# A change to a kernel

A Trainium2 kernel in raw Bass. Each change is traced through the code before it is run; then its result is given, and at the end why.

## The inputs

From the reference program:

~~~python
kernel_name = 'mk_gps_d1_gnn_r8_794c06'
~~~

The reference program's inputs, by name, type and shape:

~~~text
x: float32 [6250, 256]
src: int32 [100000]
dst: int32 [100000]
edge_attr_16: float32 [100000, 16]
edge_attr_4: float32 [100000, 4]
L0_gnn_W_n: float32 [256, 256]
L0_gnn_attn_l: float32 [8, 32, 4]
L0_gnn_attn_r: float32 [8, 32, 4]
L0_gnn_attn_m: float32 [8, 16, 4]
L0_mix_w_qkv: float32 [1536, 256]
L0_mix_w_out: float32 [256, 512]
L0_mix_b_out: float32 [256]
L0_ffn_router_w: float32 [8, 256]
L0_ffn_w1: float32 [8, 682, 256]
L0_ffn_w2: float32 [8, 256, 682]
L0_ffn_w3: float32 [8, 682, 256]
~~~

## The kernel

This version passes the check below. Parts that the changes do not touch are left out, as marked.

~~~python
from contextlib import ExitStack
import numpy as np
import concourse.bass as bass
from concourse import mybir
P = 128
F32 = mybir.dt.float32
I32 = mybir.dt.int32
ALU = mybir.AluOpType
ACT = mybir.ActivationFunctionType
AX = mybir.AxisListType
ds = bass.ds
NODES, DIM = 6250, 256
EDGES, EPRO, TYPES = 100000, 16, 4
GHEADS, GDIM = 8, 32
MHEADS, MDIM = 8, 64
INNER = MHEADS * MDIM
EXPERTS, HID = 8, 682
# ... lines 18 to 20 left out
NT = 2 * -(-NODES // (2 * P))
NP = NT * P
KC = DIM // P
ET = 7
GROUP = ET * P
NG = 4 * -(-EDGES // (4 * GROUP))
EP = NG * GROUP
NBUF = 4
HT = GHEADS * TYPES
ROW = DIM + HT
AGG = DIM + GHEADS
# ... lines 32 to 37 stand in the diff
    table = nc.dram_tensor("node_table", [NP, ROW], F32).ap()
    er_table = nc.dram_tensor("right_scores", [NP, HT], F32).ap()
    pens_d = nc.dram_tensor("chain_penalties", [NG + 2, 4 * P], F32).ap()
    agg_d = nc.dram_tensor("aggregate", [NP, AGG], F32).ap()
    with ExitStack() as ctx:
        ident = ctx.enter_context(nc.sbuf_tensor("ident", [P, P], F32))
        iota_row = ctx.enter_context(nc.sbuf_tensor("iota_row", [P, P], F32))
        iota_col = ctx.enter_context(nc.sbuf_tensor("iota_col", [P, 1], F32))
        zeros = ctx.enter_context(nc.sbuf_tensor("zeros", [P, 512], F32))
        eps_col = ctx.enter_context(nc.sbuf_tensor("eps_col", [P, 1], F32))
        mix = ctx.enter_context(nc.sbuf_tensor("mix_matrix", [P, KC, DIM], F32))
        constants(nc, ident, iota_row, iota_col, zeros, eps_col)
        project_nodes(nc, x, w_n, w_nT, attn_lr, ident, eps_col, zeros, xnT_d, table, er_table, agg_d)
# ... lines 51 to 57 stand in the diff
        with eng.Fori(1, count) as i:
            body(i)
    return run
def tools(nc, ctx, tag):
    def sb(name, shape, dt=F32):
        return ctx.enter_context(nc.sbuf_tensor(f"{tag}_{name}", shape, dt))
    def ps(name):
        return ctx.enter_context(nc.psum_tensor(f"{tag}_{name}", [P, 512], F32))
    taken = []
    ctx.callback(lambda: (nc.clear_and_free_semaphores(taken), nc.all_engine_barrier()))
    def sem(name):
        taken.append(nc.alloc_semaphore(f"{tag}_{name}"))
        return taken[-1]
    passed = sem("passed")
    def hold(eng):
        eng.sem_inc(passed, 1)
    def sems(name, n=2):
        return [sem(f"{name}{j}") for j in range(n)]
    return sb, ps, sem, sems, hold
def constants(nc, ident, iota_row, iota_col, zeros, eps_col):
    with ExitStack() as ctx:
        sb, ps, sem, sems, hold = tools(nc, ctx, "const")
        row_i, col_i = sb("row_i", [P, P], I32), sb("col_i", [P, 1], I32)
        blank, counted = sem("blank"), sem("counted")
        block = ctx.enter_context(nc.Block())
        @block.gpsimd
        def _(pool):
            pool.memset(zeros[:, :], 0.0)
            pool.memset(eps_col[:, :], EPS)
            pool.memset(ident[:, :], 0.0).then_inc(blank, 1)
            pool.iota(row_i[:, :], [[1, P]], base=0, channel_multiplier=0).then_inc(counted, 1)
            pool.iota(col_i[:, :], [[1, 1]], base=0, channel_multiplier=1).then_inc(counted, 1)
            pool.wait_ge(blank, 1)
            pool.affine_select(out=ident[:, :], in_=ident[:, :], compare_op=ALU.not_equal, fill=1.0,
                               base=0, pattern=[[-1, P]], channel_multiplier=1)
        @block.vector
        def _(dve):
            dve.wait_ge(counted, 2)
            dve.tensor_copy(iota_row[:, :], row_i[:, :])
            dve.tensor_copy(iota_col[:, :], col_i[:, :])
def project_nodes(nc, x, w_n, w_nT, attn_lr, ident, eps_col, zeros, xnT_d, table, er_table, agg_d):
    WID = DIM + 2 * HT
    with ExitStack() as ctx:
        sb, ps, sem, sems, hold = tools(nc, ctx, "proj")
        wn_T, lr = sb("wnT", [P, KC, DIM]), sb("lr", [P, KC, 2 * HT])
        wcat = sb("wcat", [P, KC, WID])
        xt, xn = sb("x", [P, 2, DIM]), sb("xn", [P, 2, DIM])
        stats, mv = sb("stats", [P, 2, 6]), sb("mv", [P, 2, 2])
        sd, rs = sb("sd", [P, 2]), sb("rs", [P, 2])
        xT, proj = sb("xT", [P, 2, KC, P]), sb("proj", [P, 2, WID])
        pT, pP = [ps("T0"), ps("T1")], [ps("P0"), ps("P1")]
        weights_in, scores_folded, wcat_ready = sem("weights_in"), sem("scores_folded"), sem("wcat_ready")
        x_in, stats_ok, mv_ok, sd_ok, rs_ok, xn_ok, turned, xT_ok, projected, proj_ok, stored = (
            sems(n) for n in ("x_in", "stats", "mv", "sd", "rs", "xn", "turned", "xT", "projected", "proj_ok", "stored"))
        cleared = sem("cleared")
        block = ctx.enter_context(nc.Block())
        @block.sync
        def _(sp):
# ... lines 116 to 118 left out
            for t in range(NT):
                sp.dma_start(agg_d[t * P:(t + 1) * P, :], zeros[:, 0:AGG]).then_inc(cleared, 16)
            @turns(sp, NT // 2)
            def _(i):
                for b in range(2):
                    t = 2 * i + b
                    sp.wait_ge(xn_ok[b], i)
                    hold(sp)
                    sp.dma_start(xt[:, b, :], x[ds(t * P, P), :]).then_inc(x_in[b], 16)
            sp.wait_ge(cleared, 16 * NT)
        @block.gpsimd
        def _(pool):
            @turns(pool, NT // 2)
            def _(i):
                for b in range(2):
                    t = 2 * i + b
                    pool.wait_ge(xT_ok[b], i + 1)
                    pool.dma_start(xnT_d[ds(t, 1), :, :].rearrange("o p n -> (o p) n"),
                                   xT[:, b, :, :].rearrange("p k n -> p (k n)")).then_inc(stored[b], 16)
                    pool.wait_ge(proj_ok[b], i + 1)
                    pool.dma_start(table[ds(t * P, P), :], proj[:, b, 0:ROW]).then_inc(stored[b], 16)
                    pool.dma_start(er_table[ds(t * P, P), :], proj[:, b, ROW:WID]).then_inc(stored[b], 16)
            for b in range(2):
                pool.wait_ge(stored[b], 48 * (NT // 2))
# ... lines 143 to 166 left out
        def _(act):
            @turns(act, NT // 2)
            def _(i):
                for b in range(2):
                    t = 2 * i + b
                    act.wait_ge(mv_ok[b], i + 1)
                    act.activation(sd[:, b:b + 1], mv[:, b, 1:2], ACT.Sqrt, bias=eps_col[:, 0:1]).then_inc(sd_ok[b], 1)
                    act.wait_ge(turned[b], i + 1)
                    act.wait_ge(stored[b], 48 * i)
                    act.activation(xT[:, b, :, :].rearrange("p k n -> p (k n)"), pT[b][:, 0:KC * P],
                                   ACT.Copy).then_inc(xT_ok[b], 1)
        @block.tensor
        def _(pe):
            pe.wait_ge(weights_in, 48)
            for m in range(KC):
                for k in range(KC):
                    last = pe.matmul(pP[0][:, m * 2 * HT:(m + 1) * 2 * HT], wn_T[:, k, m * P:(m + 1) * P],
# ... lines 184 to 187 left out
            def _(i):
                for b in range(2):
# ... lines 190 to 192 left out
                    for k in range(KC):
                        last = pe.transpose(pT[b][:, k * P:(k + 1) * P], xn[:, b, k * P:(k + 1) * P], ident[:, :])
# ... lines 195 to 206 left out
        sb, ps, sem, sems, hold = tools(nc, ctx, "mix")
        wkv, wmean = sb("wkv", [P, KC, KV]), sb("wmean", [P, KC * GROUPS])
        wq, wo = sb("wq", [P, PAIRS, DIM]), sb("wo", [P, PAIRS, DIM])
        xT = sb("xT", [P, 2, KC * P])
# ... lines 211 to 221 left out
        block = ctx.enter_context(nc.Block())
        @block.sync
        def _(sp):
            sp.dma_start(wkv[:, :, :], w_kvT.rearrange("(k p) n -> p k n", p=P)).then_inc(weights_in, 16)
            sp.dma_start(wq[:, :, :], w_q.rearrange("(k p) n -> p k n", p=P)).then_inc(weights_in, 16)
            sp.dma_start(wo[:, :, :], w_oT.rearrange("(k p) n -> p k n", p=P)).then_inc(weights_in, 16)
            @turns(sp, NT // 2)
            def _(i):
                for b in range(2):
                    t = 2 * i + b
                    sp.wait_ge(kv_ok[b], i)
                    hold(sp)
                    sp.dma_start(xT[:, b, :], xnT_d[ds(t, 1), :, :].rearrange("o p n -> (o p) n")).then_inc(xT_in[b], 16)
# ... lines 235 to 278 left out
            def _(i):
                for b in range(2):
                    t = 2 * i + b
                    act.wait_ge(kv_ok[b], i + 1)
                    act.wait_ge(var_ok[b], i)
                    for h in range(2):
                        act.activation(sq[:, b, h * INNER:(h + 1) * INNER], pkv[b][h][:, :], ACT.Square).then_inc(sq_ok[b], 1)
                    act.wait_ge(dots_ok[b], i)
                    act.activation(vc[:, b, :], pkv[b][1][:, :], ACT.Copy).then_inc(vc_ok[b], 1)
                    act.wait_ge(var_ok[b], i + 1)
                    act.activation(sd[:, b, :], var[:, b, :], ACT.Sqrt, bias=eps_col[:, 0:1],
                                   scale=1.0 / MDIM).then_inc(sd_ok[b], 1)
# ... lines 291 to 329 left out
def edges(nc, src, dst, dst_first, dst_last, dst_head, dst_tail, dst_before, dst_after, dst_cols, mask, epro, attn_m,
          ident, iota_row, iota_col, zeros, table, er_table, pens_d, agg_d):
    GA = NG + 2
    H, TT = GHEADS, TYPES
    with ExitStack() as ctx:
        sb, ps, sem, sems, hold = tools(nc, ctx, "edge")
# ... lines 336 to 345 left out
        dstb, oht, oh = sb("dstb", [P, 2, GROUP], I32), sb("oht", [P, 2, GROUP]), sb("oh", [P, 2, ET, P])
# ... lines 347 to 357 left out
        pB = ps("B")
# ... lines 359 to 361 left out
        group_in, oht_ok, oh_ok, r_done, z_ok, zm_ok, s_ok, e_ok, f_ok, b_ok, m_ok, tails_up = (
            sems(n) for n in ("group_in", "oht", "oh", "r_done", "z", "zm", "s", "e", "f", "b", "m", "tails_up"))
        seed_ok, rscan_ok, lscan_ok, c_ok, d_ok, cd_up, uc_ok, ud_ok, m2_ok, m3_ok, q_ok, fd_ok, fac_ok, cs_ok = (
            sems(n) for n in ("seed", "rscan", "lscan", "c", "d", "cd_up", "uc", "ud", "m2", "m3", "q", "fd", "fac", "cs"))
        penx_ok, osum_ok, stored, carry_up = (sems(n) for n in ("penx", "osum", "stored", "carry_up"))
# ... lines 367 to 369 left out
        block = ctx.enter_context(nc.Block())
# ... lines 371 to 400 left out
            def _(i):
                for b in range(4):
                    g, c, u = 4 * i + b, b % 2, 2 * i + b // 2
                    w = sp.value_load(dst_first[0:1, ds(g, 1)], min_val=0, max_val=NP - P)
                    sp.wait_ge(osum_ok[c], u + 1)
                    hold(sp)
                    sp.wait_ge(stored[1 - c], 16 * (2 * i + (b + 1) // 2))
                    hold(sp)
                    sp.dma_start(agg_d[ds(w, P), :], osum[:, c, :]).then_inc(stored[c], 16)
                    load(g + 2, c, u + 1)
# ... lines 411 to 417 left out
            def _(i):
                for b in range(4):
                    g = 4 * i + b
                    pool.wait_ge(out_done[b], i)
                    pool.tensor_copy(idx[:, b, :], src_all[:, ds(g, 1), :].rearrange("p o t -> p (o t)")).then_inc(idx_ok[b], 1)
                    pool.wait_ge(idx_ok[b], i + 1)
                    hold(pool)
                    for t in range(ET):
                        pool.indirect_dma_start(G[:, b, t, :], None, table, bass.IndirectOffsetOnAxis(idx[:, b, t:t + 1], 0)
                                                ).then_inc(gathered[b], 16)
        @block.vector
        def _(dve):
            dve.wait_ge(indices_in, 64)
            n = 0
            def then(ins):
                nonlocal n
                n += 1
                ins.then_inc(pre, 1)
                dve.wait_ge(pre, n)
# ... lines 437 to 472 left out
            def _(i):
                for b in range(4):
# ... lines 475 to 531 left out
                    dve.tensor_tensor(cs[:, c, 0:DIM].rearrange("p (h d) -> p h d", h=H), pC[0:1, 0:DIM].rearrange("p (h d) -> p h d", h=H),
                                      fac[:, c, :].rearrange("p (h o) -> p h o", o=1).to_broadcast([1, H, GDIM]), ALU.mult).then_inc(cs_ok[c], 1)
                    dve.tensor_tensor(cs[:, c, DIM:AGG], pC[0:1, DIM:AGG], fac[:, c, :], ALU.mult).then_inc(cs_ok[c], 1)
                    dve.wait_ge(p_ok[b], i + 1)
                    g4 = G[:, b, :, 0:DIM].rearrange("p t (h d) -> p t h d", h=H)
                    dve.tensor_tensor(g4, g4, G[:, b, :, DIM:AGG].rearrange("p t (h o) -> p t h o", o=1)
                                      .to_broadcast([P, ET, H, GDIM]), ALU.mult).then_inc(msg_ok[b], 1)
        @block.scalar
        def _(act):
            act.wait_ge(ready, 1)
            @turns(act, NG // 4)
            def _(i):
                for b in range(4):
                    g, c, u = 4 * i + b, b % 2, 2 * i + b // 2
                    act.wait_ge(b_ok[c], u)
                    for k, a in enumerate((pen_prev, pen_next)):
                        act.activation(penx[:, c, k, :].rearrange("p (h t) -> p h t", h=H), a[:, ds(g, 1), :].to_broadcast([P, H, ET]),
                                       ACT.Copy).then_inc(penx_ok[c], 1)
# ... lines 550 to 558 left out
                    act.wait_ge(stored[c], 16 * u)
                    act.wait_ge(carry_up[c], u + c)
                    act.activation(osum[:, c, :], pO[c][:, 0:AGG], ACT.Copy).then_inc(osum_ok[c], 1)
        @block.tensor
        def _(pe):
            pe.wait_ge(ready, 1)
            pe.wait_ge(small_in, 32)
            def scores(c, u):
# ... lines 567 to 569 left out
                for t in range(ET):
                    o = pR[c][:, t * HT:(t + 1) * HT]
                    pe.matmul(o, ep[:, c, t * P:(t + 1) * P], am[:, :], start=True, stop=False)
                    last = pe.matmul(o, oht[:, c, t * P:(t + 1) * P], erw[:, c, :], start=False, stop=True)
                last.then_inc(r_done[c], 1)
            pe.matmul(pC[0:1, 0:AGG], zeros[:, 0:1], zeros[:, 0:AGG], start=True, stop=True).then_inc(carry_up[1], 1)
            scores(0, 0)
            @turns(pe, NG // 4)
            def _(i):
                for b in range(4):
                    g, c, u = 4 * i + b, b % 2, 2 * i + b // 2
                    ends = [a[:, c, :].rearrange("p (h t) -> p h t", h=H) for a in (f1, b1)]
# ... lines 582 to 586 left out
                    pe.transpose(pA[c][0:H, P:2 * P], ends[1][:, :, 0], ident[:, :]).then_inc(tails_up[c], 1)
# ... lines 588 to 593 left out
                    pe.transpose(pB[:, c * 2 * H + H:c * 2 * H + 2 * H], dd[:, c, :], ident[0:H, 0:H]).then_inc(cd_up[c], 1)
                    scores(1 - c, 2 * i + (b + 1) // 2)
                    pe.wait_ge(msg_ok[b], i + 1)
                    pe.wait_ge(oh_ok[c], u + 1)
                    pe.wait_ge(osum_ok[c], u)
                    for t in range(ET):
                        pe.matmul(pO[c][:, 0:AGG], oh[:, c, t, :], G[:, b, t, 0:AGG], start=(t == 0), stop=False)
                    pe.wait_ge(cs_ok[c], 2 * u + 2)
# ... lines 602 to 616 stand in the diff
        xt, ag, xT = sb("x", [P, 2, DIM]), sb("agg", [P, 2, AGG]), sb("xT", [P, 2, KC * P])
        bias, rw, iota8 = sb("bias", [P, DIM]), sb("rw", [P, KC, E]), sb("iota8", [P, E])
        iota8_i = sb("iota8_i", [P, E], I32)
        den, rden, gr, x2 = sb("den", [P, 2, GHEADS]), sb("rden", [P, 2, GHEADS]), sb("gr", [P, 2, DIM]), sb("x2", [P, 2, DIM])
        xa, xb = sb("xa", [P, 2, DIM]), sb("xb", [P, 2, DIM])
        stats, mv, sd, rs = sb("stats", [P, 2, 6]), sb("mv", [P, 2, 2]), sb("sd", [P, 2]), sb("rs", [P, 2])
        xn, xT2 = sb("xn", [P, 2, DIM]), sb("xT2", [P, 2, KC * P])
        lg, top, nm, pr, sm, rsm = sb("lg", [P, 2, E]), sb("top", [P, 2, E]), sb("nm", [P, 2]), sb("pr", [P, 2, E]), sb("sm", [P, 2]), sb("rsm", [P, 2])
        topi, topf = sb("topi", [P, 2, E], mybir.dt.uint32), sb("topf", [P, 2, E])
        oh = sb("oh", [P, 2, 2, E])
        prn, tp, dn, rdn, gt = sb("prn", [P, 2, E]), sb("tp", [P, 2, E]), sb("dn", [P, 2]), sb("rdn", [P, 2]), sb("gt", [P, 2, E])
        pm, pT, pl = [ps("m0"), ps("m1")], [ps("T0"), ps("T1")], [ps("l0"), ps("l1")]
        const_in, counted, iota_ok = sem("const_in"), sem("counted"), sem("iota_ok")
# ... lines 630 to 636 stand in the diff
            sp.dma_start(bias[:, :], b_out.to_broadcast([P, DIM])).then_inc(const_in, 16)
            sp.dma_start(rw[:, :, :], router.rearrange("(k p) e -> p k e", p=P)).then_inc(const_in, 16)
            @turns(sp, NT // 2)
            def _(i):
                for b in range(2):
                    t = 2 * i + b
                    sp.wait_ge(x2_ok[b], i)
                    hold(sp)
                    sp.dma_start(xt[:, b, :], x[ds(t * P, P), :]).then_inc(tile_in[b], 16)
                    sp.dma_start(ag[:, b, :], agg_d[ds(t * P, P), :]).then_inc(tile_in[b], 16)
                    sp.dma_start(xT[:, b, :], xnT_d[ds(t, 1), :, :].rearrange("o p n -> (o p) n")).then_inc(tile_in[b], 16)
# ... lines 648 to 668 stand in the diff
                for b in range(2):
                    t = 2 * i + b
                    n = 0
                    def then(ins):
                        nonlocal n
                        n += 1
                        ins.then_inc(own[b], 1)
                        dve.wait_ge(own[b], OWN * i + n)
                    col = lambda a: a[:, b:b + 1]
                    dve.wait_ge(tile_in[b], 48 * i + 48)
                    then(dve.tensor_scalar(den[:, b, :], ag[:, b, DIM:AGG], 1e-30, None, ALU.max))
                    then(dve.reciprocal(rden[:, b, :], den[:, b, :]))
                    then(dve.tensor_tensor(gr[:, b, :].rearrange("p (h d) -> p h d", h=GHEADS), ag[:, b, 0:DIM].rearrange("p (h d) -> p h d", h=GHEADS),
                                           rden[:, b, :].rearrange("p (h o) -> p h o", o=1).to_broadcast([P, GHEADS, GDIM]), ALU.mult))
# ... lines 683 to 689 stand in the diff
                    hold(dve)
                    dve.bn_aggr(mv[:, b, :], stats[:, b, :]).then_inc(mv_ok[b], 1)
# ... lines 692 to 697 stand in the diff
                    dve.wait_ge(lg_ok[b], i + 1)
                    hold(dve)
                    then(dve.max(top[:, b, :], lg[:, b, :]))
                    hold(dve)
                    then(dve.max_index(topi[:, b, :], top[:, b, :], lg[:, b, :]))
                    then(dve.tensor_copy(topf[:, b, :], topi[:, b, :]))
                    dve.tensor_scalar(col(nm), top[:, b, 0:1], -1.0, None, ALU.mult).then_inc(nm_ok[b], 1)
                    dve.wait_ge(pr_ok[b], i + 1)
                    then(dve.tensor_reduce(col(sm), pr[:, b, :], AX.X, ALU.add))
                    then(dve.reciprocal(col(rsm), col(sm)))
                    then(dve.tensor_scalar(prn[:, b, :], pr[:, b, :], col(rsm), None, ALU.mult))
# ... lines 709 to 720 stand in the diff
            def _(i):
                for b in range(2):
# ... lines 723 to 735 stand in the diff
                    pe.wait_ge(tile_in[b], 48 * i + 48)
                    pe.wait_ge(x2_ok[b], i)
                    for k in range(KC):
                        last = pe.matmul(pm[b][:, 0:DIM], xT[:, b, k * P:(k + 1) * P], mix[:, k, :], start=(k == 0), stop=(k == KC - 1))
                    last.then_inc(mixed[b], 1)
                    pe.wait_ge(xn_ok[b], i + 1)
                    pe.wait_ge(xT2_ok[b], i)
                    for k in range(KC):
                        last = pe.transpose(pT[b][:, k * P:(k + 1) * P], xn[:, b, k * P:(k + 1) * P], ident[:, :])
                    last.then_inc(turned[b], 1)
                    pe.wait_ge(xT2_ok[b], i + 1)
                    pe.wait_ge(lg_ok[b], i)
# ... lines 748 to 851 stand in the diff
    a = {k: np.asarray(v) for k, v in inputs.items()}
    def rows(v, n):
        return np.concatenate([v, np.zeros((n - v.shape[0],) + v.shape[1:], v.dtype)])
    src = rows(a["src"], EP)
    dst = np.concatenate([a["dst"], np.full(EP - EDGES, NODES, a["dst"].dtype)])
    grouped = dst.reshape(NG, P, ET)
    head, tail = grouped[:, :, 0].reshape(-1), grouped[:, :, -1].reshape(-1)
    before = np.concatenate([np.full(1, -1, dst.dtype), tail[:-1]])
    after = np.concatenate([head[1:], np.full(1, -1, dst.dtype)])
    chain = [rows(v.reshape(NG, P), NG + 2) for v in (head, tail, before, after)]
    first, last = rows(grouped[:, 0, 0], NG + 2)[None], rows(grouped[:, -1, -1], NG + 2)[None]
# ... lines 863 to 876 left out
    w2T = np.zeros((EXPERTS, HP, DIM), np.float32)
    w2T[:, :HID] = a["L0_ffn_w2"].transpose(0, 2, 1)
    arrays = dict(
        x=rows(a["x"], NP), src=src.reshape(NG, P, ET).transpose(1, 0, 2), dst=grouped.transpose(1, 0, 2),
        dst_first=first, dst_last=last, dst_head=chain[0], dst_tail=chain[1], dst_before=chain[2], dst_after=chain[3],
        dst_cols=columns, mask=mask, epro=epro, w_n=a["L0_gnn_W_n"], w_nT=a["L0_gnn_W_n"].T,
        attn_lr=lr.reshape(DIM, 2 * HT), attn_m=attn_m, w_kvT=w_qkv[INNER:].T, w_q=w_qkv[:INNER],
        w_oT=a["L0_mix_w_out"].T, b_out=a["L0_mix_b_out"][None], router=a["L0_ffn_router_w"].T,
        w1T=hidden_columns(a["L0_ffn_w1"]), w3T=hidden_columns(a["L0_ffn_w3"]), w2T=w2T)
# ... lines 886 to 892 stand in the diff
~~~

## The check

Each version is built for the chip and then run in the instruction-level simulator with its race detector on. The run must end, and the outputs must be finite and agree with the reference within bounds. A version can fail by a data race, a semaphore race, a deadlock, NaN or inf, wrong values, a read of memory that it has not written, or a refusal by the build. The simulator fills memory that was never written with NaN and refuses most reads of bytes that still belong to an earlier tile.

## Change 1, to the kernel above

~~~diff
--- before.py
+++ after.py
@@ -32,6 +32,11 @@
 HC = 6
 HW = -(-HID // HC)
 HP = HC * HW
+SENT = DIM + 2
+BLK = 2 * P
+CAP = NP + BLK
+NBLK = 2 * -(-((2 * NODES + EXPERTS * (BLK - 1)) // BLK) // 2)
+TRASH = float(1 << 20)
 def build(nc, x, src, dst, dst_first, dst_last, dst_head, dst_tail, dst_before, dst_after, dst_cols, mask, epro,
           w_n, w_nT, attn_lr, attn_m, w_kvT, w_q, w_oT, b_out, router, w1T, w3T, w2T, out):
     xnT_d = nc.dram_tensor("xn_transposed", [NT, P, KC * P], F32).ap()
@@ -51,7 +56,7 @@
         mix_matrix(nc, xnT_d, w_kvT, w_q, w_oT, zeros, eps_col, mix)
         edges(nc, src, dst, dst_first, dst_last, dst_head, dst_tail, dst_before, dst_after, dst_cols, mask, epro,
               attn_m, ident, iota_row, iota_col, zeros, table, er_table, pens_d, agg_d)
-        feed_forward(nc, x, xnT_d, agg_d, mix, b_out, router, w1T, w3T, w2T, ident, eps_col, out)
+        feed_forward(nc, x, xnT_d, agg_d, mix, b_out, router, w1T, w3T, w2T, ident, eps_col, zeros, out)
 def turns(eng, count):
     def run(body):
         body(0)
@@ -602,15 +607,17 @@
                     pe.matmul(pO[c][:, 0:AGG], e0[:, :], cs[:, c, :], start=False, stop=True).then_inc(out_done[b], 1)
                     pe.wait_ge(osum_ok[c], u + 1)
                     pe.matmul(pC[0:1, 0:AGG], lastc[:, c:c + 1], osum[:, c, :], start=True, stop=True).then_inc(carry_up[c], 1)
-def feed_forward(nc, x, xnT_d, agg_d, mix, b_out, router, w1T, w3T, w2T, ident, eps_col, out):
+def feed_forward(nc, x, xnT_d, agg_d, mix, b_out, router, w1T, w3T, w2T, ident, eps_col, zeros, out):
     E = EXPERTS
     x2_d = nc.dram_tensor("x_after_mixing", [NP, DIM], F32).ap()
-    xT2_d = nc.dram_tensor("xn2_transposed", [NT, P, KC * P], F32).ap()
+    sent_d = nc.dram_tensor("rows_by_expert", [E * CAP + BLK, SENT], F32).ap()
+    y_d = nc.dram_tensor("expert_outputs", [2 * NP, DIM], F32).ap()
     with ExitStack() as outer:
-        gates = outer.enter_context(nc.sbuf_tensor("gates", [P, NT, E], F32))
-        combine(nc, x, xnT_d, agg_d, mix, b_out, router, ident, eps_col, x2_d, xT2_d, gates)
-        experts(nc, x2_d, xT2_d, w1T, w3T, w2T, gates, out)
-def combine(nc, x, xnT_d, agg_d, mix, b_out, router, ident, eps_col, x2_d, xT2_d, gates):
+        counts = outer.enter_context(nc.sbuf_tensor("counts", [P, E], F32))
+        combine(nc, x, xnT_d, agg_d, mix, b_out, router, ident, eps_col, x2_d, sent_d, counts)
+        experts(nc, sent_d, counts, w1T, w3T, w2T, ident, zeros, y_d)
+        finish(nc, x2_d, y_d, out)
+def combine(nc, x, xnT_d, agg_d, mix, b_out, router, ident, eps_col, x2_d, sent_d, counts):
     E = EXPERTS
     with ExitStack() as ctx:
         sb, ps, sem, sems, hold = tools(nc, ctx, "comb")
@@ -630,7 +637,14 @@
         tile_in, mixed, turned, xT2_ok, routed, stored, sd_ok, x2_ok, xn_ok, mv_ok, pr_ok, nm_ok, lg_ok = (
             sems(n) for n in ("tile_in", "mixed", "turned", "xT2", "routed", "stored", "sd", "x2", "xn", "mv", "pr", "nm", "lg"))
         own = sems("own")
-        OWN = 21
+        OWN = 25
+        valid, code, lim, trash = sb("valid", [P, NT]), sb("code", [P, NT, 2], I32), sb("lim", [P, NT]), sb("trash", [P, NT])
+        node_i, ind, pos = sb("node_i", [P, NT], I32), sb("ind", [P, 2, E]), sb("pos", [P, 2, E])
+        nxt, upper, ones = sb("nxt", [P, 2, E]), sb("upper", [P, P]), sb("ones", [P, P])
+        pick, slot, slot_i = sb("pick", [P, 2, 2, E]), sb("slot", [P, 2, 2]), sb("slot_i", [P, 2, 2], I32)
+        oh2, rows = sb("oh2", [P, 2, 2, E]), sb("rows", [P, 2, 2, SENT])
+        ind_ok, ranked, pos_ok, slot_ok, sent, rows_ok = (sems(n) for n in ("ind", "ranked", "pos", "slot", "sent", "rows"))
+        tri, consts = sem("tri"), sem("consts")
         block = ctx.enter_context(nc.Block())
         @block.sync
         def _(sp):
@@ -648,21 +662,39 @@
         @block.gpsimd
         def _(pool):
             pool.iota(iota8_i[:, :], [[1, E]], base=0, channel_multiplier=0).then_inc(counted, 1)
+            pool.iota(node_i[:, :], [[P, NT]], base=0, channel_multiplier=1).then_inc(counted, 1)
+            pool.iota(code[:, :, :], [[2 * P, NT], [1, 2]], base=0, channel_multiplier=2).then_inc(counted, 1)
+            pool.memset(ones[:, :], 1.0).then_inc(counted, 1)
+            pool.memset(upper[:, :], 1.0).then_inc(tri, 1)
+            pool.wait_ge(tri, 1)
+            pool.affine_select(out=upper[:, :], in_=upper[:, :], compare_op=ALU.is_gt, fill=0.0,
+                               base=0, pattern=[[1, P]], channel_multiplier=-1).then_inc(counted, 1)
             @turns(pool, NT // 2)
             def _(i):
                 for b in range(2):
                     t = 2 * i + b
                     pool.wait_ge(x2_ok[b], i + 1)
                     pool.dma_start(x2_d[ds(t * P, P), :], x2[:, b, :]).then_inc(stored[b], 16)
-                    pool.wait_ge(xT2_ok[b], i + 1)
-                    pool.dma_start(xT2_d[ds(t, 1), :, :].rearrange("o p n -> (o p) n"), xT2[:, b, :]).then_inc(stored[b], 16)
+                    pool.wait_ge(slot_ok[b], i + 1)
+                    pool.wait_ge(rows_ok[b], 3 * i + 3)
+                    hold(pool)
+                    for k in range(2):
+                        pool.indirect_dma_start(sent_d, bass.IndirectOffsetOnAxis(slot_i[:, b, k:k + 1], 0), rows[:, b, k, :], None,
+                                                bounds_check=E * CAP - 1, oob_is_err=False).then_inc(sent[b], 16)
             for b in range(2):
-                pool.wait_ge(stored[b], 32 * (NT // 2))
+                pool.wait_ge(stored[b], 16 * (NT // 2))
+                pool.wait_ge(sent[b], 32 * (NT // 2))
         @block.vector
         def _(dve):
-            dve.wait_ge(counted, 1)
+            dve.wait_ge(counted, 5)
             dve.tensor_copy(iota8[:, :], iota8_i[:, :]).then_inc(iota_ok, 1)
-            dve.wait_ge(iota_ok, 1)
+            dve.tensor_copy(lim[:, :], node_i[:, :]).then_inc(iota_ok, 1)
+            dve.wait_ge(iota_ok, 2)
+            dve.tensor_scalar(valid[:, :], lim[:, :], float(NODES), None, ALU.is_lt).then_inc(iota_ok, 1)
+            dve.tensor_scalar(nxt[:, 0, :], iota8[:, :], float(CAP), None, ALU.mult).then_inc(iota_ok, 1)
+            dve.wait_ge(iota_ok, 4)
+            dve.tensor_scalar(trash[:, :], valid[:, :], -TRASH, TRASH, ALU.mult, ALU.add).then_inc(iota_ok, 1)
+            dve.wait_ge(iota_ok, 5)
             dve.wait_ge(const_in, 32)
             @turns(dve, NT // 2)
             def _(i):
@@ -683,7 +715,7 @@
                     then(dve.tensor_tensor(xa[:, b, :], gr[:, b, :], xt[:, b, :], ALU.add))
                     dve.wait_ge(mixed[b], i + 1)
                     then(dve.tensor_tensor(xb[:, b, :], pm[b][:, 0:DIM], bias[:, :], ALU.add))
-                    dve.wait_ge(stored[b], 32 * i)
+                    dve.wait_ge(stored[b], 16 * i)
                     dve.tensor_tensor(x2[:, b, :], xa[:, b, :], xb[:, b, :], ALU.add).then_inc(x2_ok[b], 1)
                     dve.wait_ge(x2_ok[b], i + 1)
                     then(dve.bn_stats(stats[:, b, :], x2[:, b, :]))
@@ -692,6 +724,7 @@
                     dve.wait_ge(sd_ok[b], i + 1)
                     then(dve.reciprocal(col(rs), col(sd)))
                     dve.wait_ge(turned[b], i)
+                    dve.wait_ge(rows_ok[b], 3 * i)
                     dve.tensor_scalar(xn[:, b, :], x2[:, b, :], mv[:, b, 0:1], col(rs), ALU.subtract, ALU.mult).then_inc(xn_ok[b], 1)
                     dve.wait_ge(routed[b], i + 1)
                     dve.tensor_copy(lg[:, b, :], pl[b][:, 0:E]).then_inc(lg_ok[b], 1)
@@ -709,12 +742,26 @@
                     for k in range(2):
                         then(dve.tensor_scalar(oh[:, b, k, :], iota8[:, :], topf[:, b, k:k + 1], None, ALU.is_equal))
                     then(dve.tensor_tensor(tp[:, b, :], oh[:, b, 0, :], oh[:, b, 1, :], ALU.add))
+                    dve.tensor_scalar(ind[:, b, :], tp[:, b, :], valid[:, ds(t, 1)], None, ALU.mult).then_inc(ind_ok[b], 1)
                     then(dve.tensor_tensor(gt[:, b, :], tp[:, b, :], prn[:, b, :], ALU.mult))
                     then(dve.tensor_reduce(col(dn), gt[:, b, :], AX.X, ALU.add))
                     then(dve.tensor_scalar(col(rdn), col(dn), 1e-9, None, ALU.add))
                     then(dve.reciprocal(col(dn), col(rdn)))
-                    then(dve.tensor_scalar(gates[:, ds(t, 1), :].rearrange("p o e -> p (o e)"), gt[:, b, :], col(dn), None, ALU.mult))
+                    then(dve.tensor_scalar(tp[:, b, :], gt[:, b, :], col(dn), None, ALU.mult))
+                    both = lambda a: a[:, b, :].rearrange("p (o e) -> p o e", o=1).to_broadcast([P, 2, E])
+                    then(dve.tensor_tensor(oh2[:, b, :, :], oh[:, b, :, :], both(tp), ALU.mult))
+                    dve.wait_ge(sent[b], 32 * i)
+                    dve.tensor_reduce(rows[:, b, :, DIM + 1], oh2[:, b, :, :], AX.X, ALU.add).then_inc(rows_ok[b], 1)
+                    dve.tensor_copy(rows[:, b, :, DIM:DIM + 1].bitcast(I32), code[:, ds(t, 1), :].rearrange("p o (k n) -> p (o k) n", n=1)).then_inc(rows_ok[b], 1)
+                    dve.wait_ge(ranked[b], i + 1)
+                    then(dve.tensor_tensor(pos[:, b, :], nxt[:, b, :], pl[b][:, E:2 * E], ALU.add))
+                    dve.tensor_tensor(nxt[:, 1 - b, :], nxt[:, b, :], pl[b][:, 2 * E:3 * E], ALU.add).then_inc(pos_ok[b], 1)
+                    then(dve.tensor_tensor(pick[:, b, :, :], oh[:, b, :, :], both(pos), ALU.mult))
+                    then(dve.tensor_reduce(slot[:, b, :], pick[:, b, :, :], AX.X, ALU.add))
+                    dve.tensor_scalar(slot_i[:, b, :], slot[:, b, :], trash[:, ds(t, 1)], None, ALU.add).then_inc(slot_ok[b], 1)
+                    dve.wait_ge(pos_ok[b], i + 1)
                     assert n == OWN, n
+            dve.tensor_copy(counts[:, :], nxt[:, 0, :]).then_inc(consts, 1)
         @block.scalar
         def _(act):
             @turns(act, NT // 2)
@@ -723,13 +770,17 @@
                     act.wait_ge(mv_ok[b], i + 1)
                     act.activation(sd[:, b:b + 1], mv[:, b, 1:2], ACT.Sqrt, bias=eps_col[:, 0:1]).then_inc(sd_ok[b], 1)
                     act.wait_ge(turned[b], i + 1)
-                    act.wait_ge(stored[b], 32 * i)
+                    act.wait_ge(stored[b], 16 * i)
                     act.activation(xT2[:, b, :], pT[b][:, 0:KC * P], ACT.Copy).then_inc(xT2_ok[b], 1)
+                    act.wait_ge(sent[b], 32 * i)
+                    act.activation(rows[:, b, :, 0:DIM], xn[:, b, :].rearrange("p (o n) -> p o n", o=1).to_broadcast([P, 2, DIM]),
+                                   ACT.Copy).then_inc(rows_ok[b], 1)
                     act.wait_ge(nm_ok[b], i + 1)
                     act.activation(pr[:, b, :], lg[:, b, :], ACT.Exp, bias=nm[:, b:b + 1]).then_inc(pr_ok[b], 1)
         @block.tensor
         def _(pe):
             pe.wait_ge(const_in, 32)
+            pe.wait_ge(counted, 5)
             @turns(pe, NT // 2)
             def _(i):
                 for b in range(2):
@@ -748,104 +799,214 @@
                     for k in range(KC):
                         last = pe.matmul(pl[b][:, 0:E], xT2[:, b, k * P:(k + 1) * P], rw[:, k, :], start=(k == 0), stop=(k == KC - 1))
                     last.then_inc(routed[b], 1)
-def experts(nc, x2_d, xT2_d, w1T, w3T, w2T, gates, out):
-    E, B = EXPERTS, 3 * P
+                    pe.wait_ge(ind_ok[b], i + 1)
+                    pe.wait_ge(pos_ok[b], i)
+                    pe.matmul(pl[b][:, E:2 * E], upper[:, :], ind[:, b, :], start=True, stop=True)
+                    pe.matmul(pl[b][:, 2 * E:3 * E], ones[:, :], ind[:, b, :], start=True, stop=True).then_inc(ranked[b], 1)
+def experts(nc, sent_d, counts, w1T, w3T, w2T, ident, zeros, y_d):
+    E, TB = EXPERTS, BLK // P
     with ExitStack() as ctx:
         sb, ps, sem, sems, hold = tools(nc, ctx, "ffn")
-        w1, w3, w2 = sb("w1", [P, E, KC, HP]), sb("w3", [P, E, KC, HP]), sb("w2", [HW, E, HC, DIM])
-        xT, acc = sb("xT", [P, 2, KC * P]), sb("acc", [P, 2, DIM])
-        s1, h = sb("s1", [HW, 2, B]), sb("h", [HW, 2, 2, B])
-        ph1, ph3, py = [ps("h1a"), ps("h1b")], [ps("h3a"), ps("h3b")], [ps("y0"), ps("y1")]
-        w_in = sem("w_in")
-        tile_in, stored, acc_ok, own = (sems(n) for n in ("tile_in", "stored", "acc", "own"))
-        h_up, s_ok, h_ok, y_up, y_used = (sems(n) for n in ("h_up", "s", "h", "y_up", "y_used"))
+        w1, w3, w2 = sb("w1", [P, 2, KC, HP]), sb("w3", [P, 2, KC, HP]), sb("w2", [HW, 2, HC, DIM])
+        xr, xT, y = sb("xr", [P, 2, TB, SENT]), sb("xT", [P, 2, KC, BLK]), sb("y", [P, 2, TB, DIM])
+        s1, h = sb("s1", [HW, 2, 2, BLK]), sb("h", [HW, 3, 2, BLK])
+        J = NP // BLK
+        filler = sb("filler", [P, TB, SENT])
+        cap_i, cap_f, cnt, step_i, step_f = sb("cap_i", [1, E], I32), sb("cap_f", [1, E]), sb("cnt", [1, E]), sb("step_i", [1, J], I32), sb("step_f", [1, J])
+        more, nblk, ends = sb("more", [1, E, J]), sb("nblk", [1, E]), sb("ends", [1, E])
+        blk_i, blk_f = sb("blk_i", [1, NBLK], I32), sb("blk_f", [1, NBLK])
+        past, which, took, start = sb("past", [1, NBLK, E]), sb("which", [1, NBLK]), sb("took", [1, NBLK, E]), sb("start", [1, NBLK])
+        row_f, row0, ex_f = sb("row_f", [1, NBLK]), sb("row0", [1, NBLK]), sb("ex_f", [1, NBLK])
+        tab, fill_i, fill_f = sb("tab", [1, 2, NBLK], I32), sb("fill_i", [1, E], I32), sb("fill_f", [1, E])
+        ph1, ph3, py, pT = [ps("h1a"), ps("h1b")], [ps("h3a"), ps("h3b")], [ps("ya"), ps("yb")], [ps("Ta"), ps("Tb")]
+        counted, own, table_ok, filled = sem("counted"), sem("own"), sem("table_ok"), sem("filled")
+        w_in, x_in, turned, xT_ok, y_up, y_ok, stored = (sems(n) for n in ("w_in", "x_in", "turned", "xT", "y_up", "y", "stored"))
+        h_up, s_ok = sems("h_up"), sems("s")
+        h_ok = sems("h", 3)
+        y_used = sem("y_used")
         block = ctx.enter_context(nc.Block())
+        @block.gpsimd
+        def _(pool):
+            pool.iota(cap_i[:, :], [[CAP, E]], base=0, channel_multiplier=0).then_inc(counted, 1)
+            pool.iota(step_i[:, :], [[BLK, J]], base=0, channel_multiplier=0).then_inc(counted, 1)
+            pool.iota(blk_i[:, :], [[1, NBLK]], base=0, channel_multiplier=0).then_inc(counted, 1)
+            pool.iota(filler[:, :, DIM:DIM + 1].bitcast(I32), [[0, TB], [0, 1]], base=2 * NP, channel_multiplier=0).then_inc(counted, 1)
+            @turns(pool, NBLK // 2)
+            def _(i):
+                for b in range(2):
+                    pool.wait_ge(y_ok[b], TB * i + TB)
+                    hold(pool)
+                    for tt in range(TB):
+                        pool.indirect_dma_start(y_d, bass.IndirectOffsetOnAxis(xr[:, b, tt, DIM:DIM + 1].bitcast(I32), 0),
+                                                y[:, b, tt, :], None, bounds_check=2 * NODES - 1, oob_is_err=False).then_inc(stored[b], 16)
+            for b in range(2):
+                pool.wait_ge(stored[b], 16 * TB * (NBLK // 2))
+        @block.vector
+        def _(dve):
+            n = 0
+            def then(ins, sem=own):
+                nonlocal n
+                n += 1
+                ins.then_inc(own, 1)
+                dve.wait_ge(own, n)
+            dve.wait_ge(counted, 4)
+            then(dve.memset(filler[:, :, 0:DIM], 0.0))
+            then(dve.memset(filler[:, :, DIM + 1:SENT], 0.0))
+            then(dve.tensor_copy(cap_f[:, :], cap_i[:, :]))
+            then(dve.tensor_copy(step_f[:, :], step_i[:, :]))
+            then(dve.tensor_copy(blk_f[:, :], blk_i[:, :]))
+            then(dve.tensor_copy(fill_i[:, :], counts[0:1, :]))
+            then(dve.tensor_tensor(cnt[:, :], counts[0:1, :], cap_f[:, :], ALU.subtract))
+            then(dve.tensor_tensor(more[:, :, :], cnt[:, :].rearrange("p (e o) -> p e o", o=1).to_broadcast([1, E, J]),
+                                   step_f[:, :].rearrange("p (o j) -> p o j", o=1).to_broadcast([1, E, J]), ALU.is_gt))
+            then(dve.tensor_reduce(nblk[:, :], more[:, :, :], AX.X, ALU.add))
+            then(dve.tensor_copy(ends[:, :], nblk[:, :]))
+            for e in range(1, E):
+                then(dve.tensor_tensor(ends[:, e:e + 1], ends[:, e:e + 1], ends[:, e - 1:e], ALU.add))
+            then(dve.tensor_tensor(past[:, :, :], blk_f[:, :].rearrange("p (s o) -> p s o", o=1).to_broadcast([1, NBLK, E]),
+                                   ends[:, :].rearrange("p (o e) -> p o e", o=1).to_broadcast([1, NBLK, E]), ALU.is_ge))
+            then(dve.tensor_reduce(which[:, :], past[:, :, :], AX.X, ALU.add))
+            then(dve.tensor_tensor(took[:, :, :], past[:, :, :], nblk[:, :].rearrange("p (o e) -> p o e", o=1).to_broadcast([1, NBLK, E]), ALU.mult))
+            then(dve.tensor_reduce(start[:, :], took[:, :, :], AX.X, ALU.add))
+            then(dve.tensor_tensor(row0[:, :], blk_f[:, :], start[:, :], ALU.subtract))
+            then(dve.tensor_scalar(row0[:, :], row0[:, :], float(BLK), None, ALU.mult))
+            then(dve.scalar_tensor_tensor(row_f[:, :], which[:, :], float(CAP), row0[:, :], ALU.mult, ALU.add))
+            then(dve.tensor_scalar(tab[:, 0, :], row_f[:, :], float(E * CAP), None, ALU.min))
+            then(dve.tensor_scalar(tab[:, 1, :], which[:, :], float(E - 1), None, ALU.min))
+            dve.sem_inc(table_ok, 1)
+            @turns(dve, NBLK // 2)
+            def _(i):
+                for b in range(2):
+                    s = 2 * i + b
+                    for g in range(3):
+                        q = (3 * b + g) % 2
+                        nq = 3 * i + (3 * b + g) // 2
+                        dve.wait_ge(s_ok[q], nq + 1)
+                        dve.wait_ge(y_up[1 - b], TB * i + TB * b)
+                        dve.tensor_tensor(h[:, g, :, :].rearrange("p c n -> p (c n)"), s1[:, q, :, :].rearrange("p c n -> p (c n)"),
+                                          ph3[q][0:HW, :], ALU.mult).then_inc(h_ok[g], 1)
+                    dve.wait_ge(stored[b], 16 * TB * i)
+                    dve.wait_ge(y_up[b], TB * i + TB)
+                    for tt in range(TB):
+                        dve.tensor_scalar(y[:, b, tt, :], py[tt][:, 0:DIM], xr[:, b, tt, DIM + 1:SENT], None, ALU.mult).then_inc(y_ok[b], 1)
         @block.sync
         def _(sp):
+            sp.wait_ge(table_ok, 1)
             for e in range(E):
-                sp.dma_start(w1[:, e, :, :], w1T[e].rearrange("(k p) n -> p k n", p=P)).then_inc(w_in, 16)
-                sp.dma_start(w3[:, e, :, :], w3T[e].rearrange("(k p) n -> p k n", p=P)).then_inc(w_in, 16)
-                sp.dma_start(w2[:, e, :, :], w2T[e].rearrange("(k p) n -> p k n", p=HW)).then_inc(w_in, 16)
-            @turns(sp, NT // 2)
-            def _(i):
-                for b in range(2):
-                    t = 2 * i + b
-                    sp.wait_ge(stored[b], 16 * i)
+                r0 = sp.value_load(fill_i[0:1, e:e + 1], min_val=0, max_val=E * CAP - BLK)
+                sp.dma_start(sent_d[ds(r0, BLK), :].rearrange("(t p) n -> p t n", p=P), filler[:, :, :]).then_inc(filled, 16)
+            sp.dma_start(sent_d[E * CAP:E * CAP + BLK, :].rearrange("(t p) n -> p t n", p=P), filler[:, :, :]).then_inc(filled, 16)
+            sp.wait_ge(filled, 16 * (E + 1))
+            @turns(sp, NBLK // 2)
+            def _(i):
+                for b in range(2):
+                    s = 2 * i + b
+                    r0 = sp.value_load(tab[0:1, 0, ds(s, 1)], min_val=0, max_val=E * CAP)
+                    ex = sp.value_load(tab[0:1, 1, ds(s, 1)], min_val=0, max_val=E - 1)
+                    sp.wait_ge(stored[b], 16 * TB * i)
                     hold(sp)
-                    sp.dma_start(xT[:, b, :], xT2_d[ds(t, 1), :, :].rearrange("o p n -> (o p) n")).then_inc(tile_in[b], 16)
-                    sp.dma_start(acc[:, b, :], x2_d[ds(t * P, P), :]).then_inc(tile_in[b], 16)
-        @block.gpsimd
-        def _(pool):
-            @turns(pool, NT // 2)
-            def _(i):
-                for b in range(2):
-                    t = 2 * i + b
-                    pool.wait_ge(acc_ok[b], E * (i + 1))
-                    pool.dma_start(out[ds(t * P, P), :], acc[:, b, :]).then_inc(stored[b], 16)
-            for b in range(2):
-                pool.wait_ge(stored[b], 16 * (NT // 2))
+                    sp.dma_start(xr[:, b, :, :], sent_d[ds(r0, BLK), :].rearrange("(t p) n -> p t n", p=P)).then_inc(x_in[b], 16)
+                    sp.wait_ge(y_up[b], TB * i)
+                    hold(sp)
+                    for w, wT in ((w1, w1T), (w3, w3T)):
+                        sp.dma_start(w[:, b, :, :], wT[ds(ex, 1), :, :].rearrange("o (k p) n -> p (o k) n", p=P)).then_inc(w_in[b], 16)
+                    sp.dma_start(w2[:, b, :, :], w2T[ds(ex, 1), :, :].rearrange("o (k p) n -> p (o k) n", p=HW)).then_inc(w_in[b], 16)
+            sp.wait_ge(stored[0], 16 * TB * (NBLK // 2))
+            sp.dma_start(xr[:, 0, :, :], sent_d[E * CAP:E * CAP + BLK, :].rearrange("(t p) n -> p t n", p=P)).then_inc(x_in[0], 16)
+        @block.scalar
+        def _(act):
+            def transposed(i, b):
+                act.wait_ge(turned[b], i + 1)
+                act.activation(xT[:, b, :, :].rearrange("p k n -> p (k n)"), pT[b][:, :], ACT.Copy).then_inc(xT_ok[b], 1)
+            @turns(act, NBLK // 2)
+            def _(i):
+                for b in range(2):
+                    transposed(i, b)
+                    for g in range(3):
+                        q = (3 * b + g) % 2
+                        nq = 3 * i + (3 * b + g) // 2
+                        act.wait_ge(h_up[q], nq + 1)
+                        act.activation(s1[:, q, :, :].rearrange("p c n -> p (c n)"), ph1[q][0:HW, :], ACT.Silu).then_inc(s_ok[q], 1)
         @block.tensor
         def _(pe):
-            pe.wait_ge(w_in, 48 * E)
-            @turns(pe, NT // 2)
-            def _(i):
-                for b in range(2):
-                    pe.wait_ge(tile_in[b], 32 * i + 32)
-                    for e in range(E):
-                        step = (2 * i + b) * E + e
-                        for f in range(2):
-                            pe.wait_ge(h_ok[f], step)
-                            for w, p in ((w1, ph1), (w3, ph3)):
-                                for m in range(3):
-                                    for k in range(KC):
-                                        c0 = (3 * f + m) * HW
-                                        last = pe.matmul(p[f][0:HW, m * P:(m + 1) * P], w[:, e, k, c0:c0 + HW], xT[:, b, k * P:(k + 1) * P],
-                                                         start=(k == 0), stop=(k == KC - 1))
-                            last.then_inc(h_up[f], 1)
-                        y = e % 2
-                        pe.wait_ge(y_used[y], (2 * i + b) * (E // 2) + e // 2)
-                        for f in range(2):
-                            pe.wait_ge(h_ok[f], step + 1)
-                            for m in range(3):
-                                last = pe.matmul(py[y][:, 0:DIM], h[:, y, f, m * P:(m + 1) * P], w2[:, e, 3 * f + m, :],
-                                                 start=(f == 0 and m == 0), stop=(f == 1 and m == 2))
-                        last.then_inc(y_up[y], 1)
+            def transposes(i, b):
+                pe.wait_ge(x_in[b], 16 * i + 16)
+                pe.wait_ge(xT_ok[b], i)
+                for k in range(KC):
+                    for tt in range(TB):
+                        last = pe.transpose(pT[b][:, k * BLK + tt * P:k * BLK + (tt + 1) * P], xr[:, b, tt, k * P:(k + 1) * P], ident[:, :])
+                last.then_inc(turned[b], 1)
+            def hidden(i, b, g):
+                q = (3 * b + g) % 2
+                for w, p in ((w1, ph1), (w3, ph3)):
+                    for m in range(2):
+                        for k in range(KC):
+                            c0 = (2 * g + m) * HW
+                            last = pe.matmul(p[q][0:HW, m * BLK:(m + 1) * BLK], w[:, b, k, c0:c0 + HW], xT[:, b, k, :],
+                                             start=(k == 0), stop=(k == KC - 1))
+                last.then_inc(h_up[q], 1)
+            def outputs(s, b, g):
+                pe.wait_ge(h_ok[g], s + 1)
+                for tt in range(TB):
+                    for m in range(2):
+                        last = pe.matmul(py[tt][:, 0:DIM], h[:, g, m, tt * P:(tt + 1) * P], w2[:, b, 2 * g + m, :],
+                                         start=(g == 0 and m == 0), stop=(g == 2 and m == 1))
+                    if g == 2:
+                        last.then_inc(y_up[b], 1)
+            transposes(0, 0)
+            @turns(pe, NBLK // 2)
+            def _(i):
+                for b in range(2):
+                    s = 2 * i + b
+                    pe.wait_ge(w_in[b], 48 * i + 48)
+                    pe.wait_ge(xT_ok[b], i + 1)
+                    pe.wait_ge(h_ok[1], s)
+                    hidden(i, b, 0)
+                    pe.wait_ge(h_ok[2], s)
+                    hidden(i, b, 1)
+                    pe.wait_ge(y_ok[1 - b], TB * (i + b))
+                    outputs(s, b, 0)
+                    hidden(i, b, 2)
+                    outputs(s, b, 1)
+                    if b == 0:
+                        transposes(i, 1)
+                    else:
+                        transposes(i + 1, 0)
+                    outputs(s, b, 2)
+def finish(nc, x2_d, y_d, out):
+    W = 4
+    whole = NODES // (W * P)
+    spans = [(r, min(P, NODES - r)) for r in range(whole * W * P, NODES, P)]
+    with ExitStack() as ctx:
+        sb, ps, sem, sems, hold = tools(nc, ctx, "fin")
+        xt, yt, ys = sb("x", [P, 2, W, DIM]), sb("y", [P, 2, W, 2, DIM]), sb("ys", [P, 2, W, DIM])
+        tile_in, sum_ok, done, stored = (sems(n) for n in ("tile_in", "sum", "done", "stored"))
+        block = ctx.enter_context(nc.Block())
+        steps = [(j * W * P, W, P) for j in range(whole)] + [(r, 1, n) for r, n in spans]
+        @block.sync
+        def _(sp):
+            for j, (r, w, n) in enumerate(steps):
+                b = j % 2
+                sp.wait_ge(stored[b], 16 * (j // 2))
+                sp.dma_start(xt[0:n, b, 0:w, :], x2_d[r:r + w * n, :].rearrange("(p w) d -> p w d", w=w)).then_inc(tile_in[b], 16)
+                sp.dma_start(yt[0:n, b, 0:w, :, :], y_d[2 * r:2 * (r + w * n), :].rearrange("(p w k) d -> p w k d", w=w, k=2)).then_inc(tile_in[b], 16)
+        @block.vector
+        def _(dve):
+            for j, (r, w, n) in enumerate(steps):
+                b = j % 2
+                dve.wait_ge(tile_in[b], 32 * (j // 2) + 32)
+                dve.wait_ge(stored[b], 16 * (j // 2))
+                dve.tensor_tensor(ys[0:n, b, 0:w, :], yt[0:n, b, 0:w, 0, :], yt[0:n, b, 0:w, 1, :], ALU.add).then_inc(sum_ok[b], 1)
+                dve.wait_ge(sum_ok[b], j // 2 + 1)
+                dve.tensor_tensor(ys[0:n, b, 0:w, :], ys[0:n, b, 0:w, :], xt[0:n, b, 0:w, :], ALU.add).then_inc(done[b], 1)
         @block.scalar
         def _(act):
-            @turns(act, NT // 2)
-            def _(i):
-                for b in range(2):
-                    for e in range(E):
-                        step = (2 * i + b) * E + e
-                        for f in range(2):
-                            act.wait_ge(h_up[f], step + 1)
-                            act.wait_ge(h_ok[f], step)
-                            act.activation(s1[:, f, :], ph1[f][0:HW, 0:B], ACT.Silu).then_inc(s_ok[f], 1)
-        @block.vector
-        def _(dve):
-            @turns(dve, NT // 2)
-            def _(i):
-                for b in range(2):
-                    t = 2 * i + b
-                    dve.wait_ge(tile_in[b], 32 * i + 32)
-                    def add_y(e):
-                        y = e % 2
-                        dve.wait_ge(y_up[y], (2 * i + b) * (E // 2) + e // 2 + 1)
-                        if e:
-                            dve.wait_ge(acc_ok[b], E * i + e)
-                        dve.scalar_tensor_tensor(acc[:, b, :], py[y][:, 0:DIM], gates[:, ds(t, 1), e:e + 1].rearrange("p o e -> p (o e)"), acc[:, b, :],
-                                                 ALU.mult, ALU.add).then_inc(acc_ok[b], 1)
-                        dve.wait_ge(acc_ok[b], E * i + e + 1)
-                        dve.sem_inc(y_used[y], 1)
-                    for e in range(E):
-                        step = (2 * i + b) * E + e
-                        for f in range(2):
-                            dve.wait_ge(s_ok[f], step + 1)
-                            dve.tensor_tensor(h[:, e % 2, f, :], s1[:, f, :], ph3[f][0:HW, 0:B], ALU.mult).then_inc(h_ok[f], 1)
-                        if e:
-                            add_y(e - 1)
-                    add_y(E - 1)
-_OUT = (NODES, DIM)
+            for j, (r, w, n) in enumerate(steps):
+                b = j % 2
+                act.wait_ge(done[b], j // 2 + 1)
+                act.dma_start(out[r:r + w * n, :].rearrange("(p w) d -> p w d", w=w), ys[0:n, b, 0:w, :]).then_inc(stored[b], 16)
+            for b in range(2):
+                act.wait_ge(stored[b], 16 * ((len(steps) + 1 - b) // 2))
 def kernel(**inputs):
     import concourse.bacc as bacc
     from concourse.bass_utils import run_bass_kernel_spmd
@@ -886,7 +1047,7 @@
     arrays = {f"in_{k}": np.ascontiguousarray(v) for k, v in arrays.items()}
     nc = bacc.Bacc("TRN2", target_bir_lowering=False, num_devices=1)
     aps = [nc.dram_tensor(k, v.shape, mybir.dt.from_np(v.dtype), kind="ExternalInput").ap() for k, v in arrays.items()]
-    out = nc.dram_tensor("out_x", [NP, DIM], F32, kind="ExternalOutput").ap()
+    out = nc.dram_tensor("out_x", [NODES, DIM], F32, kind="ExternalOutput").ap()
     build(nc, *aps, out)
     r = run_bass_kernel_spmd(nc, [arrays], core_ids=[0])
-    return r.results[0]["out_x"][:NODES]
+    return r.results[0]["out_x"]
~~~

### Trace

1. Hunks in order.
 - Constants SENT, BLK, CAP, NBLK, TRASH.
 - `feed_forward`: DRAM `sent_d`, `y_d`, SBUF `counts`, three phases.
 - `combine`: OWN 21 to 25, rank tables, `rows`, `slot_i`, semaphores ind/ranked/pos/slot/sent/rows; Pool drops the `xT2_d` store and scatters into `sent_d`; `stored` goes from 32 to 16 per turn.
 - `combine` on DVE, ACT and PE: slots, row copies, two extra matmuls into `pl[b]`.
 - `experts`: rewritten as 58 blocks of 256 rows, eight PSUM tensors.
 - `finish`: new; `out` has NODES rows.

2. Constants. NT=50, NP=6400, CAP=6656. In NBLK, unary minus binds first: (-14540)//256=-57, -57//2=-29, so NBLK=58. The total of per-expert ceilings is at most 56, so 58 suffices. An expert holds at most 6250 rows, and 6250+256 < 6656.

3. OWN. `then` calls: den, rden, gr, xa, xb, bn_stats, rs (7); max, max_index, topf (10); sm, rsm, prn (13); two oh, tp (16); gt, dn, rdn, dn (20); tp, oh2, pos, pick, slot (25). The assertion holds.

4. Setup in `combine`. Pool increments `counted` by iota, iota, iota, memset and affine_select: 5, which DVE and PE await. `upper` keeps 1 where m-p>0, so upper.T @ ind is the number of earlier rows: an exclusive rank. DVE `iota_ok` reaches 2, then 4, then 5, each awaited before the dependent read. `trash` is 0 for valid nodes and 2^20 for the rest.

5. Does the running offset survive the slots? Tile 0 reads `nxt[:,0]` and writes `nxt[:,1]`; tile 1 writes `nxt[:,0]`. `dve.wait_ge(pos_ok[b], i + 1)` precedes the next read. After tile 49 slot 0 holds e*CAP+count, copied to `counts`. All values are below 2^24. The copy ends the DVE stream, and nothing waits for its `consts` increment; the kernel's `iota_row` copy in `constants` is likewise read by later blocks without a wait on a semaphore of its own, and block exit is not printed.

6. PSUM `pl[b]`. Logits use columns 0:8, ranks 8:16, sums 16:24 of one bank. A `start=True` clears written-bits over the whole bank and not the data, as the Trainium skill states for PSUM. Each group is complete before the next starts. PE writes ranks after `ind_ok`, which follows DVE's read into `lg`; DVE reads ranks after `ranked`. The next logits for that b need `xn_ok`, which DVE raises only after its wait on `pos_ok[b]`. No bank overlap.

7. Does anything overwrite `rows`, `slot_i` or `xn` early? Three `rows_ok` increments per turn: one ACT, two DVE. Pool awaits 3i+3 and `slot_ok` i+1. At i=1 ACT and DVE wait `sent[b]` >= 32, both scatters of turn 0; `slot_i` is written after that same DVE wait. DVE waits `rows_ok` 3i before rewriting `xn`, so ACT's copy has finished. ACT's read of `xn` follows `turned`, which follows `xn_ok`. ACT and DVE write `rows` concurrently, but in separate columns: 0:256 against 256 and 257. Exact addresses are disjoint.

8. `xT2` lost its DMA reader. ACT's rewrite needs `turned[b]` i+1, and PE issued the earlier logits before that transpose; matmuls complete in program order by the Trainium skill's TensorE page. Old `stored` values 32 all became 16, including the final Pool wait.

9. Scatter targets. Two DMAs per tile are in flight together on `sent_d`. Slots differ by expert and rank, so real addresses never repeat; invalid rows carry at least 2^20, beyond `bounds_check=E * CAP - 1`, with `oob_is_err=False`. Node codes 2*node+k are int32 copied int32 to int32, below 12800, exact in DVE's fp32. How finely the race check sees an indirect write is not shown; by address there is no conflict.

10. Block table. `more` has J=25 steps, 25*256=6400 >= 6250. `which` counts ended experts; surplus blocks get min(row, E*CAP), the spare 256 rows, and expert 7. `value_load` bounds: largest fill start 7*6656+6250=52842 <= 52992. Every table step waits on `own`, then `dve.sem_inc(table_ok, 1)`.

11. Is any read row unwritten? Each expert's 256 rows from its count are filled, covering the round-up; the spare block is filled too. SP waits `filled` 144 = 16*9. Filler has zero features and weight, and index 12800 beyond 12499, so its scatter is skipped. `filler` columns are all written: Pool column 256 before `counted` 4, then DVE memsets.

12. Space. PSUM in `experts`: h1, h3, y, T, two each: 8 banks, exactly full. Earlier phases' PSUM is stack-scoped. SBUF weights are now 10944+10944+12288 bytes, well below the old all-expert tables.

13. Hidden banks by hand. Block 0 (b=0) uses q=0,1,0; block 1 uses 1,0,1. Block 1 g0 on q1 follows block 0 g1: `h_ok[1]` >= 1 is awaited. Block 1 g1 on q0 follows block 0 g2: `h_ok[2]` >= 1. Each g2 follows its own g0, closed by `outputs(s, b, 0)` waiting `h_ok[0]` s+1. The nq counts run 3 per q per trip, matching `h_up` and `s_ok`. `s1[q]` is safe through the same chain.

14. `h` has one slot per g. DVE waits `y_up[1 - b]` at 2i+2b: block 1 needs 2, block 2 needs `y_up[1]` 2. That is the previous block's last output. `py` reuse waits `y_ok[1 - b]` at 2(i+b): block 1 needs `y_ok[0]` 2. Accumulation in each `py[tt]` bank has one start and is interrupted only by work in other banks.

15. Is there a cycle? At block (i,1) PE runs `transposes(i + 1, 0)` before `outputs(s, b, 2)`. It needs SP's next x load, which needs `stored[0]` 32(i+1), from block (i,0), whose outputs PE already issued; DVE evacuates them before block (i,1)'s h. SP's preceding wait, `y_up[1]` 2i, belongs to block (i-1,1). No cycle. Last trip: `transposes(29, 0)` needs `x_in[0]` 480; the loop gives 464 and SP's trailing load the last 16, awaiting only block 56's scatters.

16. Weight overwrite: SP waits `y_up[b]` 2i, after all w1, w3 and w2 reads of that slot. `xr` overwrite: `stored[b]` 32i covers Pool's indices, DVE's gate column and PE's transposes. `y` overwrite: the same semaphore. Shapes: `o (k p) n` has stride KC*P*HP for o, mergeable with k. The gate scalar is a [P,1] fp32 operand.

17. `finish`. whole=12, one span (6144,106), 13 steps. SP and DVE wait `stored[b]` 16*(j//2); `sum_ok` separates the in-place adds. Final waits: 7 and 6 stores, matching even and odd steps. Each y row below 12500 is written by one scatter.

18. Nothing found breaks order, counts or values. The riskiest access is the reuse of `rows` and `slot_i` under in-flight scatters, closed by `dve.wait_ge(sent[b], 32 * i)` and ACT's twin. Remaining doubt is how the check treats indirect writes and interleaved columns (a race), and builder limits. The forecast is a pass.

Verdict before the run: it passes the check (chance of passing: 73 in 100).

### Result

The version passed the check.

## Why change 1 passed

A near version deadlocked:

~~~text
DeadlockException: Deadlock detected!
simulate(): machine quiescent with 7 timeline(s) still parked — deadlock:
  The program has branches, so an instruction said to be still to come may never run.
  Core 0: PE is stuck at I-4189 (EventSemaphore, just before kernel.py:938): ffn_x_in0 (Sem107) is 448 and must be >= 464. Everything found on this core that adds to it has run; SP I-3851 (DMACopy, kernel.py:908) is the last in program order.
[cut]
~~~

From that version to this one:

~~~diff
--- before.py
+++ after.py
@@ -912,9 +912,10 @@
                         sp.dma_start(w[:, b, :, :], wT[ds(ex, 1), :, :].rearrange("o (k p) n -> p (o k) n", p=P)).then_inc(w_in[b], 16)
                     sp.dma_start(w2[:, b, :, :], w2T[ds(ex, 1), :, :].rearrange("o (k p) n -> p (o k) n", p=HW)).then_inc(w_in[b], 16)
+            sp.wait_ge(stored[0], 16 * TB * (NBLK // 2))
+            sp.dma_start(xr[:, 0, :, :], sent_d[E * CAP:E * CAP + BLK, :].rearrange("(t p) n -> p t n", p=P)).then_inc(x_in[0], 16)
         @block.scalar
         def _(act):
             def transposed(i, b):
                 act.wait_ge(turned[b], i + 1)
-                act.wait_ge(h_up[1 - b if False else b], 0)
                 act.activation(xT[:, b, :, :].rearrange("p k n -> p (k n)"), pT[b][:, :], ACT.Copy).then_inc(xT_ok[b], 1)
             @turns(act, NBLK // 2)
@@ -926,6 +927,4 @@
                         nq = 3 * i + (3 * b + g) // 2
                         act.wait_ge(h_up[q], nq + 1)
-                        if g == 0:
-                            act.wait_ge(h_ok[1 - b if False else 0], 2 * i + b) if False else None
                         act.activation(s1[:, q, :, :].rearrange("p c n -> p (c n)"), ph1[q][0:HW, :], ACT.Silu).then_inc(s_ok[q], 1)
         @block.tensor
@@ -940,6 +939,4 @@
             def hidden(i, b, g):
                 q = (3 * b + g) % 2
-                if q == 0:
-                    pe.wait_ge(h_ok[(g + 1) % 3], 2 * i + b - (0 if g >= 2 else 0)) if False else None
                 for w, p in ((w1, ph1), (w3, ph3)):
                     for m in range(2):
~~~

The riskiest place is the software-pipelined transpose on PE. `transposes(i + 1, 0)` runs in every trip, so the last trip asks for a block that the SP loop never loads.

`NBLK` is 2 × 28 = 56, because 14540 // 256 is 56, so there are 28 trips. The loop raises `x_in[0]` by 16 per trip, to 448. In the last trip, i = 27, PE calls `transposes(28, 0)`, whose `pe.wait_ge(x_in[b], 16 * i + 16)` needs 464.

The near version lacked SP's trailing load. Its message names exactly this: `ffn_x_in0` "is 448 and must be >= 464", with everything that adds to it already run. The `outputs(s, b, 2)` of the last block, behind that wait, could never issue.

The passing version adds `sp.dma_start(xr[:, 0, :, :], ...).then_inc(x_in[0], 16)`, which reaches 464. Its guard, `sp.wait_ge(stored[0], 16 * TB * (NBLK // 2))`, asks for 896. That is block 54's scatters, whose outputs PE has already issued, so no new cycle arises. The guard also keeps the load off `xr` while Pool still reads indices from it. The rows loaded are the spare block, already written from `filler`.

The deciding rule, that a wait needs enough increments, comes from the code and the message.

On a chip. No chip run of this version is shown, and a pass in the simulator leaves that open.

The trace in hindsight. Step 15 decided it: it found the trailing load that supplies the last 16.

False numbers:
- Step 2, "-57//2=-29, so NBLK=58", and step 1, "58 blocks": the inner parentheses divide before the minus, so -56//2 = -28 and `NBLK` is 56. That equals the bound on ceilings, so it still suffices.
- Step 15, "needs `x_in[0]` 480; the loop gives 464": the call is `transposes(28, 0)`, needing 464 with 448 from the loop, as the message confirms. "block 56's scatters" are block 54's.

Step 5 leaned on a block exit that is not printed. The pass settles step 18's doubts for the checker only: no race was raised over indirect writes or interleaved columns.

To carry over. When a pipelined loop prefetches for trip i + 1 inside trip i, compute the last trip's wait target from the constants, minding parentheses, and find the extra increment outside the producer's loop that meets it. Check also that the extra load waits for the slot's earlier readers.
